# A change to a kernel

A Trainium2 kernel in raw Bass. Each change is traced through the code before it is run; then its result is given, and at the end why.

## The inputs

From the reference program:

~~~python
kernel_name = 'mk_sandwich_d2_jaxref_r8_c45b1c'
~~~

The reference program's inputs, by name, type and shape:

~~~text
L0_attn_X: float32 [2, 1024, 256]
L0_attn_Wq: float32 [256, 256]
L0_attn_bq: float32 [256]
L0_attn_Wk: float32 [256, 256]
L0_attn_bk: float32 [256]
L0_attn_Wv: float32 [256, 256]
L0_attn_bv: float32 [256]
L0_attn_Wo: float32 [256, 256]
L0_attn_bo: float32 [256]
L0_ffn_w_gate: int8 [256, 1024]
L0_ffn_w_up: int8 [256, 1024]
L0_ffn_w_down: int8 [1024, 256]
L0_ffn_s_gate: float32 [1024]
L0_ffn_s_up: float32 [1024]
L0_ffn_s_down: float32 [256]
L1_attn_W: float32 [256, 768]
L1_attn_b: float32 [768]
L1_ffn_w1: float32 [1024, 256]
L1_ffn_b1: float32 [1024]
L1_ffn_w2: float32 [256, 1024]
L1_ffn_b2: float32 [256]
~~~

## The kernel

This version passes the check below. Parts that the changes do not touch are left out, as marked.

~~~python
from contextlib import ExitStack
import numpy as np
from concourse import mybir
F32 = mybir.dt.float32
F16 = mybir.dt.float16
BF16 = mybir.dt.bfloat16
I8 = mybir.dt.int8
ALU = mybir.AluOpType
ACT = mybir.ActivationFunctionType
AX_X = mybir.AxisListType.X
P = 128
HEADS = 16
QUAD = 4
BANK = 512
EPS = 1e-5
QUANT_EPS = 1e-8
XS = 16.0
WS = 64.0
QS = 16.0
FS = 1.0 / 16.0
BIG = 3.0e38
TWICE_QQ = float(np.array([QS * QS] * 2, np.float16).view(np.float32)[0])
class Tally:
    def __init__(self, sem, step=1):
        self.sem, self.step, self.count, self.value = sem, step, 0, {}
    def mark(self, *key):
        self.count += self.step
        self.value[key] = self.count
def sandwich(nc, x_in, wq, wk, wv, wo, bqk, bv, bo, wg, wu, wd, sg, su, sd, w2, b2qkv, w1t, b1, w2t, b2, out):
    B, S, D = x_in.shape
    TOK = B * S
    NT = TOK // P
    CH = BANK
    TC = CH // P
    NC = TOK // CH
    CB = S // CH
    KC = D // P
    DH = D // HEADS
    INTER = 4 * wg.shape[1]
    FB = INTER // P
    NQ = HEADS // QUAD
    NQUADS = B * NQ
    KT = S // P
    NST = 3
    assert D == KC * P and DH * 8 == P and QUAD * 32 == P and CB == 2 and NC == 4
    whole = ExitStack()
    with whole:
        def sem(name):
            return whole.enter_context(nc.semaphore(name))
        def sb(stack, name, shape, dt):
            return stack.enter_context(nc.sbuf_tensor(name, shape, dt))
        def pb(stack, name, shape, dt):
            return stack.enter_context(nc.psum_tensor(name, shape, dt))
# ... lines 54 to 58 left out
        owed = sb(whole, "owed", [P, NT], F32)
        owes = sb(whole, "owes", [P, TC], F32)
# ... lines 61 to 78 left out
        stats_o = sb(whole, "stats_o", [P, TC, 6], F32)
        stats_x = sb(whole, "stats_x", [P, TC, 6], F32)
        mv_o = sb(whole, "mv_o", [P, TC, 2], F32)
        rstd_o = sb(whole, "rstd_o", [P, TC], F32)
        mv_x = sb(whole, "mv_x", [P, TC, 2], F32)
        rstd_x = sb(whole, "rstd_x", [P, TC], F32)
        scratch = nc.dram_tensor("qk_scratch", [HEADS, 4 * DH, TOK], F16, kind="Internal")
        den_scr = nc.dram_tensor("den_scratch", [NQUADS, QUAD, S], F32, kind="Internal")
        rec_scr = nc.dram_tensor("rec_scratch", [NQUADS, QUAD, S], F32, kind="Internal")
# ... lines 88 to 96 left out
        dve_step = sem("dve_step")
# ... lines 98 to 102 left out
        owed_done = sem("owed_done")
# ... lines 104 to 108 left out
        def then(engine, name, instruction):
            steps[name] += 1
            instruction.then_inc(step_sem[name], 1)
            engine.wait_ge(step_sem[name], steps[name])
        def ln_rows(dve, mv, stats, tiles):
            for i, t in enumerate(tiles):
                last = nc.vector.bn_stats(stats[:, i, :], t)
            then(dve, "dve", last)
            for i in range(len(tiles)):
                last = nc.vector.bn_aggr(mv[:, i, :], stats[:, i, :])
            return last
        life = ExitStack()
        VW = DH + 1
        assert (NQUADS - 1) % NST == 1
        LOADS = (((0, slice(0, 2 * DH)), (2 * DH, slice(0, DH))),
                 ((0, slice(2 * DH, 3 * DH)), (DH, slice(2 * DH, 4 * DH))))
        QK_ROWS, ROWS = 3 * DH, 3 * DH + 2
        HALF = P // 2
# ... lines 127 to 140 left out
        ps = pb(whole, "ps", [P, 8, BANK], F32)
        ph = ExitStack()
# ... lines 143 to 186 left out
        ph = ExitStack()
# ... lines 188 to 194 left out
        KINDS = [([(t, 0, 4)], (slice(t, t + 1), slice(0, 4))) for t in range(TC, KT)]
# ... lines 196 to 198 left out
        DIAGONAL = len(KINDS) - 2
        PAIRS = [(pair, kind) for pair in range(2) for kind in range(len(KINDS))]
        MAXES = 2 * len(PAIRS)
        assert sum(n for k in KINDS for _, _, n in k[0]) == KT * (KT + 1) // 2
        UNITS = [(c, j) for c in range(CB) for j in range(TC * (c + 1))]
        NU = len(UNITS)
        DIAGS = [u for u, (c, j) in enumerate(UNITS) if j >= TC * c]
        JOBS = [("q", 2, 3), ("v", 2, 1), ("q", 3, 0), ("q", 3, 1), ("v", 3, 0), ("q", 3, 2), ("q", 3, 3), ("v", 3, 1)]
        PIECES_AT = {job: (4 * n + 4, 4 * n + 6) for n, job in enumerate(JOBS)}
        PLAN = ((0, 2, 2), (0, 2, 0), (0, 2, 0), (0, 2, 0), (0, 2, 2), (0, 2, 2),
                (0, 2, 2), (0, 2, 2), (0, 2, 2), (0, 2, 0), (0, 2, 0), (0, 2, 0))
        assert sum(map(sum, PLAN)) == MAXES
        def pieces_by(n, slot):
            i, u = divmod(n, NU)
            return (i + 1) * MAXES + LEAD + sum(map(sum, PLAN[:u])) + sum(PLAN[u][:slot])
        LEAD = 8
        LAG = 2
        MAX_AT = 9
# ... lines 217 to 236 left out
        def width(u):
            c, j = UNITS[u]
            first = max(CH * c, P * j)
            return first, CH * (c + 1) - first
        def max_slot(i, n):
            return (i * (MAXES + 1) + n) % 3
        ph.close()
        life.close()
        ph = whole
        NH, NA = 6, 4
# ... lines 247 to 251 left out
        h32 = sb(ph, "h32", [P, NH, CH], F32)
        qt = sb(ph, "qt", [P, KC, TOK], F32)
        kt32 = sb(ph, "kt32", [P, 2, CH], F32)
        vt32 = sb(ph, "vt32", [P, 2, CH], F32)
        sums = sb(ph, "sums", [P, 3, KC, NC], F32)
        tot = sb(ph, "tot", [P, B, 3, KC], F32)
        sq_junk = sb(ph, "sq_junk", [P, CH], BF16)
        kv_junk = sb(ph, "kv_junk", [P, CH], BF16)
        ps_slot = [ps[:, 4 + 2 * i:6 + 2 * i, :].rearrange("p a n -> p (a n)") for i in range(2)]
        ps_blk = [ps[:, 2 * i:2 * i + 2, :] for i in range(2)]
        ORDER = []
        for word in (
                "WO:0.0 WO:0.1 WO:0.2 WO:0.3 STAT0:0 ADD0:0 LNS1:0 LNN1:0 TURN1:0 LOW1:0 WO:1.0 GU:0.0 WO:1.1 GU:0.1 "
# ... lines 265 to 271 left out
                "DOWN1:3.3 TURN2:1 QKV:0.2 QKV:1.0 QKV:1.1 QKV:1.2 LNN2:2 TURN2:2 LNS2:3 KV:1 LOW2:2 LNN2:3 QKV:2.0 "
                "BACK:0 FACTOR:0 STAT2:0 TURN2:3 LOW2:3 QKV:2.1 QKV:2.2 ADD2:0 QKV:3.0 KV:2 LNS3:0 BACK:1 STAT2:1 LNN3:0 "
                "QKV:3.1 KV:3 LOW3:0 ADD2:1 QKV:3.2 FACTOR:1 LNS3:1 TURN3:0 STAT2:2 UP:0.0 UP:0.1 LNN3:1 BACK:2 ADD2:2 "
                "UP:0.2 TURN3:1 LOW3:1 UP:0.3 BACK:3 LNS3:2 STAT2:3 UP:1.0 LNN3:2 UP:1.1 ADD2:3 UP:1.2 LNS3:3 LOW3:2 "
                "UP:1.3 TURN3:2 DOWN3:0.0 DOWN3:0.1 DOWN3:0.2 UP:2.0 DOWN3:0.3 LNN3:3 STAT3:0 ADD3:0 UP:2.1 TURN3:3 "
                "UP:2.2 UP:2.3 DOWN3:1.0 DOWN3:1.1 LOW3:3 DOWN3:1.2 UP:3.0 DOWN3:1.3 UP:3.1 DOWN3:2.0 STAT3:1 UP:3.2 "
                "UP:3.3 ADD3:1 DOWN3:2.1 DOWN3:2.2 DOWN3:2.3 DOWN3:3.0 STAT3:2 DOWN3:3.1 ADD3:2 DOWN3:3.2 "
                "DOWN3:3.3 STAT3:3.0 STAT3:3.1 ADD3:3.0 ADD3:3.1 ").split():
            kind, at = word.split(":")
            ORDER.append((kind, *(int(n) for n in at.split("."))))
        LAST = NU * (NQUADS - 1)
        EARLY_TILE = {LAST + u: i for i, u in enumerate((0, 1, 2, 3))}
        EARLY_TURN = LAST + 10
        FIRST, LATE = ORDER[:TC + 6], ORDER[TC + 6:]
        assert FIRST[0][0] == "WO" and FIRST[-2][0] == "TURN1"
        SLOTTED = ("WO", "TURN1", "DOWN1", "TURN2", "BACK", "TURN3", "DOWN3")
        TILED = ("WO", "DOWN1", "DOWN3")
        slot_use = {s[0:2]: n for n, s in enumerate(s for s in ORDER if s[0] in SLOTTED and s[2:] in ((), (0,)))}
        filled = {s[0:2]: n + 1 for n, s in enumerate(
            s for s in ORDER if s[0] in SLOTTED and s[2:] == ((TC - 1,) if s[0] in TILED else ()))}
        NPAIR = {"GU": FB, "QKV": 3, "UP": FB // 2}
        BLOCKED = [s for s in ORDER if s[0] in NPAIR]
        pair_use = {s: n for n, s in enumerate(BLOCKED)}
        def numbered(*kinds):
            return {s: n for n, s in enumerate(s for s in ORDER if s[0].rstrip("0123") in kinds)}
        outs, lns, turns = numbered("STAT"), numbered("LNN"), numbered("TURN")
        adds = {("STAT" + s[0][-1], *s[1:]): n + 1 for s, n in numbered("ADD").items()}
        def part_of(s):
            return slice(0, TC) if len(s) == 2 else slice(TC // 2 * s[2], TC // 2 * (s[2] + 1))
        HIDDEN = [(s[0], s[1], f) for s in BLOCKED if s[0] != "QKV"
                  for f in ((s[2],) if s[0] == "GU" else (2 * s[2], 2 * s[2] + 1))]
        hidden = {key: m for m, key in enumerate(HIDDEN)}
        hiddens = {s: n for n, s in enumerate(dict.fromkeys(key[0:2] for key in HIDDEN))}
        BEFORE = {"LNS1": "STAT0", "LNS2": "STAT1", "LNS3": "STAT2", "GU": "TURN1", "QKV": "TURN2", "UP": "TURN3",
                  "STAT0": "WO", "STAT1": "DOWN1", "STAT2": "BACK", "STAT3": "DOWN3", "DOWN1": "GU", "DOWN3": "UP"}
        slot_free = sem("slot_free")
        x_final = sem("x_final")
        used = {n: s for s, n in slot_use.items()}
        freed, last_reads = {}, 0
        for s in ORDER:
            if s[0] in ("ADD0", "ADD2"):
                freed[(BEFORE["STAT" + s[0][-1]], *s[1:])] = x_final, adds[("STAT" + s[0][-1], *s[1:])]
            elif s[0] in ("STAT1", "ADD3") or s[0].startswith("LOW"):
                last_reads += 1
                source = "TURN" + s[0][-1] if s[0].startswith("LOW") else BEFORE["STAT" + s[0][-1]]
                freed[(source, *s[1:])] = slot_free, last_reads
        down_made = {hiddens[(BEFORE[kind], c)]: made for (kind, c), made in filled.items() if kind.startswith("DOWN")}
        def with_lag(kind, lag):
            mine = [m for m, key in enumerate(HIDDEN) if key[0] == kind]
# ... lines 321 to 331 left out
        GATED = with_lag("GU", 1)
        HIGH = with_lag("GU", 1)
        LOW = with_lag("GU", 4) | with_lag("UP", 2)
        xn_turned = [filled[t] for t in turns]
        def high_half(engine, m):
            n = hiddens[HIDDEN[m][0:2]]
            engine.wait_ge(h32_done, m + 1)
            if n >= 2 and HIDDEN[m][2] == 0:
                engine.wait_ge(slot_made, down_made[n - 2])
            nc.scalar.activation(h_hi[:, n % 2, HIDDEN[m][2], :], h32[:, m % NH, :], ACT.Copy).then_inc(hi_done, 1)
        slot_made = sem("slot_made")
        pair_made = sem("pair_made")
        out_stats = sem("out_stats")
        out_rstd = sem("out_rstd")
# ... lines 346 to 352 left out
        lo_done = sem("lo_done")
        k_done = sem("k_done")
        q_done = sem("q_done")
        kv_done = sem("kv_done")
        factor_done = sem("factor_done")
        q_scaled = sem("q_scaled")
        half_made = sem("half_made")
        stored = sem("stored")
        pair_freed = {}
        for key, n in pair_use.items():
            kind, c, f = key
            if kind == "GU":
                pair_freed[n] = (h32_done, hidden[key] + 1)
# ... lines 366 to 369 left out
            else:
                pair_freed[n] = (kv_done, 2 * (c + 1))
        def slot_index(n):
            return 0 if n < 2 else n % 2
        def slot_of(s):
            return ps_slot[slot_index(slot_use[s[0:2]])]
        def pair_of(key):
            return ps_blk[pair_use[key] % 2]
        with nc.Block() as block:
            @block.sync
            def _(sp):
                def stacks(i, *which):
                    b, g = i // NQ, i % NQ
# ... lines 383 to 397 left out
                def max_rows(i):
                    sp.wait_ge(max_split, i + 1)
                    for r in range(2):
                        sp.dma_start(q_st[i % NST][QK_ROWS + r:P:HALF].rearrange("f p (t n) -> f (p t) n", n=P),
                                     max_hl[:, i % 2, r, :]).then_inc(max_rows_in[i % 2], 16)
                def store_den(i):
                    sp.wait_ge(o_copied, CB * (i + 1))
                    sp.dma_start(den_scr[i], o_sb[DH:P:32, i % 2, :]).then_inc(den_out, 16)
                def load_den(i):
                    sp.wait_ge(den_out, 16 * (i + 1))
                    sp.dma_start(den[:, i % 2, :], den_scr[i].rearrange("h (a b) -> (h a) b", b=32)).then_inc(den_in, 16)
                def spread_den(i):
                    sp.wait_ge(rec_done, i + 1)
                    sp.dma_start(rec_scr[i].rearrange("h (a b) -> (h a) b", b=32), den[:, i % 2, :]).then_inc(rec_out, 16)
                    sp.wait_ge(rec_out, 16 * (i + 1))
                    if i >= 2:
                        sp.wait_ge(attn_done, i - 1)
                    for h in range(QUAD):
                        sp.dma_start(rec_b[32 * h:32 * h + 32, i % 2, :],
                                     rec_scr[i, h, :].partition_broadcast(32)).then_inc(rec_in[i % 2], 16)
                def gather(i):
                    sp.wait_ge(attn_done, i + 1)
                    b, g = divmod(i, NQ)
                    for h in range(QUAD):
                        k, row = divmod((QUAD * g + h) * DH, P)
                        sp.dma_start(attn[row:row + DH, k, b * S:(b + 1) * S], o_sb[32 * h:32 * h + DH, i % 2, :])\
                            .then_inc(attn_in[i % 2], 16)
                def load_x(c):
                    src = x_in.rearrange("b (n p) d -> p (b n) d", p=P)[:, TC * c:TC * (c + 1), :]
                    sp.dma_start(x[:, TC * c:TC * (c + 1), :], src).then_inc(x_loaded[c], 16)
                def store_qk(c, blocks):
                    for u in blocks:
                        m = u // 2
                        heads = scratch[m * P // DH:(m + 1) * P // DH, :, c * CH:(c + 1) * CH]
                        for a, made in ((2 * (u % 2), qk_hi), (2 * (u % 2) + 1, qk_lo)):
                            sp.wait_ge(made, 4 * c + u + 1)
                            sp.dma_start(heads[:, a * DH:(a + 1) * DH, :], qk16[:, c % 2, a, m, :]).then_inc(qk_stored[c][m], 16)
# ... lines 435 to 488 left out
            def _(pe):
                def take_slot(s):
                    n = slot_use[s[0:2]]
                    if n == 0:
                        pe.wait_ge(max_out, NQUADS)
                        pe.wait_ge(max_read, NQUADS * MAXES)
                    elif n == 3:
                        pe.wait_ge(o_copied, CB * NQUADS)
                    else:
                        pe.wait_ge(*freed[used[n - 1 if n <= 2 else n - 2]])
                    return slot_of(s)
                def take_pair(key):
                    if pair_use[key] >= 2:
                        pe.wait_ge(*pair_freed[pair_use[key] - 2])
                    elif pair_use[key] == 0:
                        pe.wait_ge(exp_done, 2 * NU * NQUADS)
                    return pair_of(key)
                def blocks(s, halves):
                    par = turns[(BEFORE[s[0]], s[1])] % 2
                    ps = take_pair(s)
                    for i, (terms, col) in enumerate(halves):
                        cols = slice(col * P, (col + 1) * P)
                        jobs = [(w, r, k) for k in range(KC) for w, r in terms]
                        for j, (w, r, k) in enumerate(jobs):
                            last = nc.tensor.matmul(ps[:, i, :], w[:, k, cols], r[:, par, k, :],
                                                    start=j == 0, stop=j == len(jobs) - 1)
                    last.then_inc(pair_made, 1)
# ... lines 516 to 531 left out
                def stage(s):
# ... lines 533 to 543 left out
                    elif kind in ("GU", "UP", "QKV"):
                        f = s[2]
                        if f == 0:
                            pe.wait_ge(*freed[(BEFORE[kind], c)])
                        if kind == "GU":
                            blocks(s, [([(w, xt_hi), (w, xt_lo)], f) for w in (wg16, wu16)])
# ... lines 550 to 553 left out
                    elif kind in ("DOWN1", "DOWN3"):
                        n, w = hiddens[(BEFORE[kind], c)], wd16 if kind == "DOWN1" else w2_16
                        if s[2] == 0:
                            take_slot(s)
                            pe.wait_ge(lo_done, FB * (n + 1))
                            pe.wait_ge(hi_done, FB * (n + 1))
                        i = s[2]
                        to = slot_of(s)[:, i * D:(i + 1) * D]
                        if kind == "DOWN3":
                            nc.tensor.matmul(to, add3[:], bias3[:, 1, :], start=True, stop=False)
                        for f in range(FB):
                            for h in (h_hi, h_lo):
                                last = nc.tensor.matmul(to, h[:, n % 2, f, i * P:(i + 1) * P], w[:, f, :],
                                                        start=kind == "DOWN1" and f == 0 and h is h_hi,
                                                        stop=f == FB - 1 and h is h_lo)
                        if s == ("DOWN3", NC - 1, TC // 2 - 1):
                            last.then_inc(half_made, 1)
                        if i == TC - 1:
                            last.then_inc(slot_made, 1)
                    elif kind == "BACK":
                        ps = take_slot(s)
                        pe.wait_ge(q_scaled, c // CB + 1)
                        for i in range(TC):
# ... lines 577 to 580 left out
                def masks(out, half):
                    rows = slice(half * HALF, (half + 1) * HALF)
                    at = half * HALF
                    lower, upper = out[:], out.rearrange("p (b n) -> p b n", n=P)[:, :, HALF:]
                    return ((lower, pick[rows, HALF:HALF + P], behind[rows, :, at:at + P]),
                            (upper, pick[rows, 0:P], behind[rows, :, at:at + HALF]))
# ... lines 587 to 619 left out
                def turn_max(i):
                    pe.wait_ge(max_full, i + 1)
                    nc.tensor.transpose(ps_m[0:QUAD * KT, max_slot(i, MAXES), 0:P],
                                        rowmax[:, i % 2].rearrange("p h t -> p (h t)"), ident[:]).then_inc(max_turned, 1)
# ... lines 624 to 661 left out
                def pieces(stop):
                    start, stop = issued[0], min(stop, NQUADS * MAXES)
                    issued[0] = max(start, stop)
                    for m in range(start, stop, 2):
                        i, k = divmod(m, MAXES)
                        piece_pair(i, k)
                        if k == 0 and i:
                            turn_max(i - 1)
                    if start < NQUADS * MAXES <= stop:
                        turn_max(NQUADS - 1)
                def turn(c):
                    pe.wait_ge(xn_done, c + 1)
                    pe.wait_ge(consts, 3)
                    if c >= 1:
                        pe.wait_ge(xt_lo_done, c)
                    for i in range(TC):
                        for k in range(KC):
                            last = nc.tensor.transpose(ps_t[:, k, i * P:(i + 1) * P], xn[:, c % 2, i, k * P:(k + 1) * P],
                                                       ident[:])
                    last.then_inc(turned, 1)
# ... lines 682 to 747 left out
            def _(act):
                sc = 1.0 / (XS * WS)
                def stage(s):
                    kind, c = s[0:2]
                    if kind.startswith("TURN"):
# ... lines 753 to 756 left out
                        nc.scalar.activation(xt_hi[:, turns[s] % 2].rearrange("p k n -> p (k n)"), slot_of(s),
                                             ACT.Copy).then_inc(turn_hi, 1)
                    elif kind == "GU":
                        f, m = s[2], hidden[s]
# ... lines 761 to 766 left out
                        nc.scalar.activation(act_out[:, m % NA, :], pair_of(s)[:, 0, :], ACT.Silu,
                                             scale=sg_sb[:, f:f + 1]).then_inc(silu_done, 1)
                    elif kind == "UP":
                        act.wait_ge(pair_made, pair_use[s] + 1)
                        for f in (2 * s[2], 2 * s[2] + 1):
# ... lines 772 to 774 left out
                            nc.scalar.activation(h32[:, m % NH, :], src, ACT.Gelu,
                                                 bias=b1_sb[:, f:f + 1], scale=1.0 / XS).then_inc(h32_done, 1)
                            if f == 0:
                                act.wait_ge(slot_made, down_made[n - 2])
                            nc.scalar.activation(h_hi[:, n % 2, f, :], src, ACT.Gelu,
                                                 bias=b1_sb[:, f:f + 1], scale=1.0 / XS).then_inc(hi_done, 1)
                    elif kind == "QKV" and s[2] < 2:
                        f = s[2]
                        act.wait_ge(pair_made, pair_use[s] + 1)
                        for i in range(2):
# ... lines 785 to 788 left out
                            else:
                                if c >= 1:
                                    act.wait_ge(kv_done, 2 * (c - 1) + i + 1)
                                nc.scalar.activation(kt32[:, i, :], src, ACT.Identity, bias=bias, scale=sc).then_inc(k_done, 1)
                            if 4 * c + 2 * f + i:
                                act.wait_ge(q_done, 4 * c + 2 * f + i)
                            nc.scalar.activation(sq_junk[:], src, ACT.Square, bias=bias, scale=sc,
                                                 accum_out=sums[:, f, i, c:c + 1]).then_inc(q_done, 1)
                    if kind in ("GU", "DOWN1"):
                        for m in HIGH.get(s, ()):
                            high_half(act, m)
                def scale_max(i):
                    act.wait_ge(max_turned, i + 1)
                    if i:
                        act.wait_ge(max_split, i)
                    nc.scalar.activation(max_scaled[:], ps_m[0:QUAD * KT, max_slot(i, MAXES), 0:P], ACT.Copy,
                                         scale=-1.0 / (QS * QS)).then_inc(max_out, 1)
                def copy_out(n):
                    i, c = divmod(n, CB)
                    act.wait_ge(pv_done, i * NU + (TC if c == 0 else NU))
                    if i >= 2 and c == 0:
                        act.wait_ge(attn_in[i % 2], 16 * QUAD * (i // 2))
                    nc.scalar.activation(o_sb[:, i % 2, c * CH:(c + 1) * CH], ps_o, ACT.Copy).then_inc(o_copied, 1)
                for n, w in enumerate((wq, wk, wv)):
                    act.dma_start(w0f[:, :, n * D:(n + 1) * D], w.rearrange("(k p) n -> p k n", p=P)).then_inc(qkv_w_loaded, 16)
                act.dma_start(bqk_sb[:], bqk).then_inc(bqk_loaded, 16)
                act.dma_start(bv_b[:], bv.partition_broadcast(P)).then_inc(bqk_loaded, 16)
                act.wait_ge(qkv_w_loaded, 48)
                nc.scalar.activation(w0_hi[:], w0f, ACT.Copy, scale=WS).then_inc(w0_hi_done, 1)
                def high(c):
                    act.wait_ge(turned, c + 1)
                    if c >= 2:
                        act.wait_ge(v_made, 2 * (c - 1))
                        act.wait_ge(qk_made, 4 * (c - 1))
                    nc.scalar.activation(xt_hi0[:, c % 2], ps_t, ACT.Copy).then_inc(xt_hi_done, 1)
                def weight_sum(i):
                    act.wait_ge(tern_loaded, 32)
                    then(act, "act", nc.scalar.activation(below[:], w12f[:, i, :], ACT.Abs, accum_out=wsum[:, i:i + 1]))
                def widen(n, dst):
                    act.wait_ge(i8_loaded, 48)
                    nc.scalar.activation(dst[:].rearrange("p a b -> p (a b)"), i8[:, n, :], ACT.Copy).then_inc(i8_cast, 1)
                high(0)
                act.wait_ge(bq_done, 1)
                for c in range(NC):
                    for u in range(4):
# ... lines 834 to 837 left out
                        nc.scalar.activation(t32[:, n % 2, :], ps_q[u % 2], ACT.Identity,
                                             bias=bqk16[:, 2 * a + m:2 * a + m + 1], scale=QS / (XS * WS)).then_inc(qk_t32, 1)
                        act.wait_ge(qk_t32, n + 1)
                        if c >= 2:
# ... lines 842 to 857 left out
                act.wait_ge(wsum_all, 1)
                nc.scalar.activation(thr[:, 0, :], ps_w, ACT.Copy, scale=1.0 / (D * INTER)).then_inc(wsum_done, 1)
                for c in range(2, NC):
                    for m in range(KC):
# ... lines 862 to 864 left out
                for i in range(NQUADS):
                    for u in range(NU):
# ... lines 867 to 872 left out
                        for pair in range(2):
                            act.wait_ge(scores_made, 2 * n + pair + 1)
                            nc.scalar.activation(probs[:, n % 3, 2 * pair:2 * pair + 2, 0:w], ps_s[:, pair, :, 0:w],
                                                 ACT.Exp, scale=0.25 / (QS * QS)).then_inc(exp_done, 1)
                        if n == EARLY_TURN:
                            stage(FIRST[-2])
# ... lines 879 to 885 left out
            def _(pool):
                def rstd(var, dst, scale, done):
                    then(pool, "pool", nc.gpsimd.tensor_scalar(dst, var, EPS, None, ALU.add))
                    last = nc.gpsimd.tensor_tensor(dst, dst, minus_half[:, 0:dst.shape[1]], ALU.pow)
                    if scale != 1.0:
                        then(pool, "pool", last)
                        last = nc.gpsimd.tensor_scalar(dst, dst, scale, None, ALU.mult)
                    last.then_inc(done, 1)
                def stage(s):
                    kind, c = s[0:2]
                    if kind == "NORM":
                        normalise(NQUADS - 1)
                    elif kind.startswith("STAT"):
                        pool.wait_ge(out_stats, outs[s] + 1)
                        rstd(mv_o[:, part_of(s), 1], rstd_o[:, part_of(s)], 1.0, out_rstd)
                        if kind != "STAT3":
                            pool.wait_ge(out_rstd, outs[s] + 1)
                            tiles = slice(TC * c, TC * (c + 1))
                            then(pool, "pool", nc.gpsimd.tensor_tensor(owes[:], mv_o[:, :, 0], rstd_o[:], ALU.mult))
                            nc.gpsimd.tensor_tensor(owed[:, tiles], owed[:, tiles], owes[:], ALU.add).then_inc(owed_done, 1)
                            pool.wait_ge(owed_done, outs[s] + 1)
                    elif kind.startswith("LNS"):
                        pool.wait_ge(x_stats, lns[("LNN" + kind[-1], c)] + 1)
                        rstd(mv_x[:, :, 1], rstd_x[:], XS, x_rstd)
                    elif kind == "FACTOR":
                        b = c
                        pool.wait_ge(q_done, 4 * CB * (b + 1))
# ... lines 913 to 917 left out
                        then(pool, "pool", nc.gpsimd.tensor_tensor(t[:, 2], t[:, 2], t[:, 1], ALU.mult))
                        nc.gpsimd.tensor_tensor(t[:, 2], t[:, 2], t[:, 0], ALU.mult).then_inc(factor_done, 1)
                    for m in LOW.get(s, ()):
                        n, f = hiddens[HIDDEN[m][0:2]], HIDDEN[m][2]
# ... lines 922 to 924 left out
                        nc.gpsimd.tensor_tensor(h_lo[:, n % 2, f, :], h32[:, m % NH, :], h_hi[:, n % 2, f, :],
                                                ALU.subtract).then_inc(lo_done, 1)
                def normalise(i):
                    pool.wait_ge(rec_in[i % 2], 16 * QUAD * (i // 2 + 1))
                    pool.wait_ge(o_copied, CB * (i + 1))
                    nc.gpsimd.tensor_tensor(o_sb[:, i % 2, :], o_sb[:, i % 2, :], rec_b[:, i % 2, :], ALU.mult).then_inc(attn_done, 1)
                then(pool, "pool", nc.gpsimd.memset(ident[:], 0.0))
                nc.gpsimd.affine_select(out=ident[:], in_=ident[:], compare_op=ALU.not_equal, fill=1.0,
# ... lines 933 to 943 left out
                def rstd_of(c):
                    pool.wait_ge(stats_done, c + 1)
                    if c >= 2:
                        pool.wait_ge(xn_done, c - 1)
                    r = rstd0[:, c % 2, :]
                    then(pool, "pool", nc.gpsimd.tensor_scalar(r, mv0[:, c % 2, :, 1], EPS, None, ALU.add))
                    then(pool, "pool", nc.gpsimd.tensor_tensor(r, r, minus_half[:, 0:TC], ALU.pow))
                    nc.gpsimd.tensor_scalar(r, r, XS, None, ALU.mult).then_inc(rstd_done, 1)
# ... lines 952 to 965 left out
                def bias_parts(n, b):
                    rest = below[:, 0:4 * D].bitcast(F32).rearrange("p (n d) -> p n d", n=2)
                    then(pool, "pool", nc.gpsimd.tensor_copy(bias3[:, n, :], b[:]))
                    then(pool, "pool", nc.gpsimd.tensor_tensor(rest[:, n, :], b[:], bias3[:, n, :], ALU.subtract))
                    then(pool, "pool", nc.gpsimd.tensor_copy(bias3[32:64, n, :], rest[32:64, n, :]))
                    then(pool, "pool", nc.gpsimd.tensor_copy(bias3[64:96, n, :], rest[64:96, n, :]))
                    then(pool, "pool", nc.gpsimd.tensor_tensor(rest[64:96, n, :], rest[64:96, n, :], bias3[64:96, n, :],
                                                               ALU.subtract))
                    nc.gpsimd.tensor_copy(bias3[64:96, n, :], rest[64:96, n, :]).then_inc(bias_made, 1)
                    pool.wait_ge(bias_made, n + 1)
# ... lines 976 to 997 left out
                then(pool, "pool", nc.gpsimd.tensor_scalar(thr[:, 1, :], thr[:, 0, :], -0.5, None, ALU.mult))
                nc.gpsimd.tensor_scalar(thr[:, 0, :], thr[:, 0, :], 0.5, None, ALU.mult).then_inc(thr_made, 1)
                def split_max(i):
                    pool.wait_ge(max_out, i + 1)
                    if i >= 2:
                        pool.wait_ge(max_rows_in[i % 2], 32 * (i // 2))
                    hi, lo = max_hl[:, i % 2, 0, :], max_hl[:, i % 2, 1, :]
                    then(pool, "pool", nc.gpsimd.tensor_copy(hi, max_scaled[:]))
                    nc.gpsimd.tensor_tensor(lo, max_scaled[:], hi, ALU.subtract).then_inc(max_split, 1)
                    pool.wait_ge(max_split, i + 1)
                split_max(0)
                for i in range(NQUADS):
                    for k, u in enumerate(DIAGS):
                        n = i * NU + u
                        if i == 0 and k == TC:
                            pool.wait_ge(wl_hi_done, 1)
                            then(pool, "pool", nc.gpsimd.tensor_scalar(wlf[:], wlf[:], WS, None, ALU.mult))
                            nc.gpsimd.tensor_tensor(wl_lo[:], wlf[:], wl_hi[:], ALU.subtract).then_inc(wl_lo_done, 1)
                        if u == MAX_AT and i + 1 < NQUADS:
                            split_max(i + 1)
# ... lines 1018 to 1029 left out
            def _(dve):
                def stage(s):
                    kind, c = s[0:2]
                    tiles = range(TC * c, TC * (c + 1))
                    if kind == "RECIP":
                        reciprocals(NQUADS - 1)
                    elif kind.startswith("STAT"):
                        source = (BEFORE[kind], c)
                        src = slot_of(source).rearrange("p (i d) -> p i d", d=D)
                        part = part_of(s)
                        if s[2:] == (0,):
                            dve.wait_ge(half_made, 1)
                        else:
                            dve.wait_ge(slot_made, filled[source])
                        if outs[s]:
                            dve.wait_ge(x_final, outs[s] - (s[2:] == (1,)))
                        if outs[s]:
                            dve.wait_ge(owed_done, min(outs[s], 3 * NC))
                        src = src[:, part]
                        if kind == "STAT1":
                            row = sd_b[:].unsqueeze(1).broadcast_to([P, TC, D])
                            nc.vector.tensor_tensor(y[:], src, row, ALU.mult).then_inc(slot_free, 1)
                            dve.wait_ge(*freed[source])
                            src = y
                        ln_rows(dve, mv_o[:, part], stats_o[:, part], [src[:, i, :] for i in range(part.stop - part.start)])\
                            .then_inc(out_stats, 1)
                    elif kind.startswith("ADD"):
                        stat = ("STAT" + kind[-1], *s[1:])
                        source = (BEFORE[stat[0]], *s[1:])
                        part = part_of(s)
                        src = y if kind == "ADD1" else slot_of(source[0:2]).rearrange("p (i d) -> p i d", d=D)
                        dve.wait_ge(out_rstd, outs[stat] + 1)
                        dve.wait_ge(out_stats, outs[stat] + 1)
                        if kind == "ADD3":
                            for i in range(part.start, part.stop):
                                last = nc.vector.tensor_scalar(y[:, i, :], src[:, i, :], mv_o[:, i, 0:1], rstd_o[:, i:i + 1],
                                                               ALU.subtract, ALU.mult)
                            last.then_inc(slot_free, 1)
                            dve.wait_ge(*freed[source])
                            dve.wait_ge(owed_done, 3 * NC)
                            for i in range(part.start, part.stop):
                                t = TC * c + i
                                last = nc.vector.scalar_tensor_tensor(x[:, t, :], x[:, t, :], owed[:, t:t + 1], y[:, i, :],
                                                                      ALU.subtract, ALU.add)
                            last.then_inc(x_final, 1)
                        else:
                            for i in range(TC):
                                t = TC * c + i
                                last = nc.vector.scalar_tensor_tensor(x[:, t, :], src[:, i, :], rstd_o[:, i:i + 1], x[:, t, :],
                                                                      ALU.mult, ALU.add)
                            last.then_inc(x_final, 1)
                    elif kind.startswith("LNS"):
                        dve.wait_ge(x_final, adds[(BEFORE[kind], c)])
                        ln_rows(dve, mv_x, stats_x, [x[:, t, :] for t in tiles]).then_inc(x_stats, 1)
                    elif kind.startswith("LNN"):
                        dve.wait_ge(x_rstd, lns[s] + 1)
# ... lines 1086 to 1092 left out
                    elif kind.startswith("LOW"):
# ... lines 1094 to 1096 left out
                        nc.vector.tensor_tensor(xt_lo[:, par].rearrange("p k n -> p (k n)"), slot_of(turn),
                                                xt_hi[:, par].rearrange("p k n -> p (k n)"), ALU.subtract).then_inc(slot_free, 1)
                    elif kind == "KV":
                        v_blocks = ("QKV", c, 2)
# ... lines 1101 to 1126 left out
                def maxima(i, n):
                    pair, kind = PAIRS[n // 2]
                    h, (blocks, (tiles, slots)) = 2 * (n % 2) + pair, KINDS[kind]
                    dve.wait_ge(max_made, i * MAXES + n + 1)
                    if i == 0 and n == 0:
                        dve.wait_ge(masks_made, 1)
                    dst = parts[:, i % 2, h, tiles, slots]
                    src = ps_m[:, max_slot(i, n), :].rearrange("p (a b k) -> p a b k", a=dst.shape[1], b=dst.shape[2])
                    nc.vector.tensor_reduce(dst, src, axis=AX_X, op=ALU.max).then_inc(max_read, 1)
                def finish_max(i):
                    dve.wait_ge(max_read, MAXES * (i + 1))
                    if i >= 2:
                        dve.wait_ge(max_turned, i - 1)
                    nc.vector.tensor_reduce(rowmax[:, i % 2], parts[:, i % 2], axis=AX_X, op=ALU.max).then_inc(max_full, 1)
                def reciprocals(i):
                    dve.wait_ge(den_in, 16 * (i + 1))
                    nc.vector.reciprocal(den[:, i % 2, :], den[:, i % 2, :]).then_inc(rec_done, 1)
                def ternary(n):
                    if n == 0:
                        dve.wait_ge(tern_loaded, 32)
                        dve.wait_ge(thr_made, 1)
                        dve.wait_ge(act_step, 2)
                        dve.wait_ge(bias_made, 2)
                    then(dve, "dve", nc.vector.tensor_scalar(below[:], w12f[:, n, :], thr[:, 1, n:n + 1], None, ALU.is_lt))
                    then(dve, "dve", nc.vector.scalar_tensor_tensor(
                        (w1_16, w2_16)[n][:].rearrange("p a b -> p (a b)"), w12f[:, n, :], thr[:, 0, n:n + 1], below[:],
                        ALU.is_gt, ALU.subtract))
                def ln(c):
                    dve.wait_ge(x_loaded[c], 16)
                    if c >= 2:
                        dve.wait_ge(rstd_done, c - 1)
                        dve.wait_ge(stats_done, c)
                    ln_rows(dve, mv0[:, c % 2], stats0, [x[:, TC * c + i, :] for i in range(TC)]).then_inc(stats_done, 1)
                def normalise(c):
                    dve.wait_ge(rstd_done, c + 1)
                    dve.wait_ge(stats_done, c + 1)
                    if c >= 2:
                        dve.wait_ge(turned, c - 1)
                    for i in range(TC):
                        last = nc.vector.tensor_scalar(xn[:, c % 2, i, :], x[:, TC * c + i, :], mv0[:, c % 2, i, 0:1],
                                                       rstd0[:, c % 2, i:i + 1], ALU.subtract, ALU.mult)
                    last.then_inc(xn_done, 1)
                def low(c):
                    dve.wait_ge(xt_hi_done, c + 1)
                    if c >= 2:
                        dve.wait_ge(v_made, 2 * (c - 1))
                        dve.wait_ge(qk_made, 4 * (c - 1))
                    nc.vector.tensor_tensor(xt_lo0[:, c % 2], ps_t, xt_hi0[:, c % 2], ALU.subtract).then_inc(xt_lo_done, 1)
                def copy_v(c, half):
                    dve.wait_ge(v_made, 2 * c + half + 1)
                    if c == 0:
                        dve.wait_ge(bqk_loaded, 32)
                    for i in range(2):
                        last = nc.vector.scalar_tensor_tensor(
                            v_aug[:, TC * c + 2 * half + i, 0:HEADS * VW].rearrange("p (h e) -> p h e", e=VW)[:, :, 0:DH],
                            ps_v[:, i, :].rearrange("p (h d) -> p h d", d=DH),
                            1.0 / (XS * WS), bv_b[:].rearrange("p (h d) -> p h d", d=DH), ALU.mult, ALU.add)
                    last.then_inc(v_done, 1)
# ... lines 1185 to 1224 left out
def kernel(**inputs):
# ... lines 1226 to 1230 left out
    def columns(v):
        return np.ascontiguousarray(v.reshape(-1, 128).T)
    def words(v):
        return np.ascontiguousarray(v).view(np.int32)
# ... lines 1235 to 1246 left out
    for name, v in arrays.items():
        v = np.ascontiguousarray(v)
        fed[f"in_{name}"] = v
        args.append(nc.dram_tensor(f"in_{name}", list(v.shape), mb.dt.from_np(v.dtype), kind="ExternalInput").ap())
    shape = a["L0_attn_X"].shape
    out = nc.dram_tensor("out_x", list(shape), mb.dt.float32, kind="ExternalOutput").ap()
# ... lines 1253 to 1255 left out
~~~

## The check

Each version is built for the chip and then run in the instruction-level simulator with its race detector on. The run must end, and the outputs must be finite and agree with the reference within bounds. A version can fail by a data race, a semaphore race, a deadlock, NaN or inf, wrong values, a read of memory that it has not written, or a refusal by the build. The simulator fills memory that was never written with NaN and refuses most reads of bytes that still belong to an earlier tile. The race detector takes semaphore waits and drains, with what follows from them, as order. Queue order serves between TensorE's matmuls and transposes, except in the row-tile case below; on another engine it does not order a compute instruction's write after an earlier compute instruction's read, whatever the distance. It also counts as data races, when nothing orders them, two engines on one PSUM bank and 32-partition quadrant, reads included; two matmuls from different row tiles of one tiling mode into one bank and quadrant; and two Pool instructions in which different Q7 cores both read or both write the same 16 partitions, the cores being counted from each operand's start partition. A wait on an engine's compute instruction covers its earlier compute instructions. Most reads of SBUF or PSUM bytes last written under another tensor's name are refused, padding included.

## Change 1, to the kernel above

~~~diff
--- before.py
+++ after.py
@@ -255,6 +255,10 @@
         vt32 = sb(ph, "vt32", [P, 2, CH], F32)
         sums = sb(ph, "sums", [P, 3, KC, NC], F32)
         tot = sb(ph, "tot", [P, B, 3, KC], F32)
+        y_l = sb(ph, "y_l", [P, TC, D], F32)
+        stats_l = sb(ph, "stats_l", [P, TC, 6], F32)
+        mv_l = sb(ph, "mv_l", [P, TC, 2], F32)
+        rstd_l = sb(ph, "rstd_l", [P, TC], F32)
         sq_junk = sb(ph, "sq_junk", [P, CH], BF16)
         kv_junk = sb(ph, "kv_junk", [P, CH], BF16)
         ps_slot = [ps[:, 4 + 2 * i:6 + 2 * i, :].rearrange("p a n -> p (a n)") for i in range(2)]
@@ -275,8 +279,8 @@
                 "UP:0.2 TURN3:1 LOW3:1 UP:0.3 BACK:3 LNS3:2 STAT2:3 UP:1.0 LNN3:2 UP:1.1 ADD2:3 UP:1.2 LNS3:3 LOW3:2 "
                 "UP:1.3 TURN3:2 DOWN3:0.0 DOWN3:0.1 DOWN3:0.2 UP:2.0 DOWN3:0.3 LNN3:3 STAT3:0 ADD3:0 UP:2.1 TURN3:3 "
                 "UP:2.2 UP:2.3 DOWN3:1.0 DOWN3:1.1 LOW3:3 DOWN3:1.2 UP:3.0 DOWN3:1.3 UP:3.1 DOWN3:2.0 STAT3:1 UP:3.2 "
-                "UP:3.3 ADD3:1 DOWN3:2.1 DOWN3:2.2 DOWN3:2.3 DOWN3:3.0 STAT3:2 DOWN3:3.1 ADD3:2 DOWN3:3.2 "
-                "DOWN3:3.3 STAT3:3.0 STAT3:3.1 ADD3:3.0 ADD3:3.1 ").split():
+                "UP:3.3 ADD3:1 DOWN3:2.1 DOWN3:2.2 DOWN3:2.3 DOWN3:3.0 STAT3:2 DOWN3:3.1 DOWN3:3.2 "
+                "DOWN3:3.3 STAT3:3.0 ADD3:2 STAT3:3.1 STAT3:3.2 ADD3:3.0 ADD3:3.1 ADD3:3.2 ").split():
             kind, at = word.split(":")
             ORDER.append((kind, *(int(n) for n in at.split("."))))
         LAST = NU * (NQUADS - 1)
@@ -294,10 +298,17 @@
         pair_use = {s: n for n, s in enumerate(BLOCKED)}
         def numbered(*kinds):
             return {s: n for n, s in enumerate(s for s in ORDER if s[0].rstrip("0123") in kinds)}
+        PARTS = (slice(0, 2), slice(2, 3), slice(3, 4))
         outs, lns, turns = numbered("STAT"), numbered("LNN"), numbered("TURN")
         adds = {("STAT" + s[0][-1], *s[1:]): n + 1 for s, n in numbered("ADD").items()}
         def part_of(s):
-            return slice(0, TC) if len(s) == 2 else slice(TC // 2 * s[2], TC // 2 * (s[2] + 1))
+            return slice(0, TC) if len(s) == 2 else PARTS[s[2]]
+        LATE_ADDS = [s for s in ORDER if s[0] == "ADD3" and s[1] >= NC // 2]
+        scaled = {("STAT3", *s[1:]): n + 1 for n, s in enumerate(LATE_ADDS)}
+        def moments(s):
+            return (stats_o, mv_o, rstd_o) if len(s) == 2 else (stats_l, mv_l, rstd_l)
+        def scaled_in(s):
+            return y if len(s) == 2 else y_l
         HIDDEN = [(s[0], s[1], f) for s in BLOCKED if s[0] != "QKV"
                   for f in ((s[2],) if s[0] == "GU" else (2 * s[2], 2 * s[2] + 1))]
         hidden = {key: m for m, key in enumerate(HIDDEN)}
@@ -311,7 +322,7 @@
         for s in ORDER:
             if s[0] in ("ADD0", "ADD2"):
                 freed[(BEFORE["STAT" + s[0][-1]], *s[1:])] = x_final, adds[("STAT" + s[0][-1], *s[1:])]
-            elif s[0] in ("STAT1", "ADD3") or s[0].startswith("LOW"):
+            elif s[0] == "STAT1" or s[0] == "ADD3" and s not in LATE_ADDS or s[0].startswith("LOW"):
                 last_reads += 1
                 source = "TURN" + s[0][-1] if s[0].startswith("LOW") else BEFORE["STAT" + s[0][-1]]
                 freed[(source, *s[1:])] = slot_free, last_reads
@@ -356,7 +367,8 @@
         kv_done = sem("kv_done")
         factor_done = sem("factor_done")
         q_scaled = sem("q_scaled")
-        half_made = sem("half_made")
+        part_made = sem("part_made")
+        y_made = sem("y_made")
         stored = sem("stored")
         pair_freed = {}
         for key, n in pair_use.items():
@@ -373,6 +385,10 @@
             return 0 if n < 2 else n % 2
         def slot_of(s):
             return ps_slot[slot_index(slot_use[s[0:2]])]
+        def tile_of(source, i):
+            if source == ("DOWN3", NC - 1) and i == TC - 1:
+                return ps[:, 0, 0:D]
+            return slot_of(source)[:, i * D:(i + 1) * D]
         def pair_of(key):
             return ps_blk[pair_use[key] % 2]
         with nc.Block() as block:
@@ -558,7 +574,7 @@
                             pe.wait_ge(lo_done, FB * (n + 1))
                             pe.wait_ge(hi_done, FB * (n + 1))
                         i = s[2]
-                        to = slot_of(s)[:, i * D:(i + 1) * D]
+                        to = tile_of((kind, c), i)
                         if kind == "DOWN3":
                             nc.tensor.matmul(to, add3[:], bias3[:, 1, :], start=True, stop=False)
                         for f in range(FB):
@@ -566,8 +582,8 @@
                                 last = nc.tensor.matmul(to, h[:, n % 2, f, i * P:(i + 1) * P], w[:, f, :],
                                                         start=kind == "DOWN1" and f == 0 and h is h_hi,
                                                         stop=f == FB - 1 and h is h_lo)
-                        if s == ("DOWN3", NC - 1, TC // 2 - 1):
-                            last.then_inc(half_made, 1)
+                        if s[0:2] == ("DOWN3", NC - 1) and i + 1 in [part.stop for part in PARTS[:-1]]:
+                            last.then_inc(part_made, 1)
                         if i == TC - 1:
                             last.then_inc(slot_made, 1)
                     elif kind == "BACK":
@@ -794,6 +810,16 @@
                                 act.wait_ge(q_done, 4 * c + 2 * f + i)
                             nc.scalar.activation(sq_junk[:], src, ACT.Square, bias=bias, scale=sc,
                                                  accum_out=sums[:, f, i, c:c + 1]).then_inc(q_done, 1)
+                    elif s in LATE_ADDS:
+                        stat = ("STAT3", *s[1:])
+                        rstd = moments(s)[2]
+                        act.wait_ge(out_rstd, outs[stat] + 1)
+                        if len(s) == 2:
+                            act.wait_ge(x_final, adds[("STAT3", c - 1)])
+                        for i in range(part_of(s).start, part_of(s).stop):
+                            last = nc.scalar.activation(scaled_in(s)[:, i, :], tile_of(("DOWN3", c), i), ACT.Copy,
+                                                        scale=rstd[:, i:i + 1])
+                        last.then_inc(y_made, 1)
                     if kind in ("GU", "DOWN1"):
                         for m in HIGH.get(s, ()):
                             high_half(act, m)
@@ -896,14 +922,16 @@
                     if kind == "NORM":
                         normalise(NQUADS - 1)
                     elif kind.startswith("STAT"):
+                        _, mv, dst = moments(s)
+                        part = part_of(s)
                         pool.wait_ge(out_stats, outs[s] + 1)
-                        rstd(mv_o[:, part_of(s), 1], rstd_o[:, part_of(s)], 1.0, out_rstd)
-                        if kind != "STAT3":
+                        rstd(mv[:, part, 1], dst[:, part], 1.0, out_rstd)
+                        if kind != "STAT3" or s in scaled:
                             pool.wait_ge(out_rstd, outs[s] + 1)
-                            tiles = slice(TC * c, TC * (c + 1))
-                            then(pool, "pool", nc.gpsimd.tensor_tensor(owes[:], mv_o[:, :, 0], rstd_o[:], ALU.mult))
-                            nc.gpsimd.tensor_tensor(owed[:, tiles], owed[:, tiles], owes[:], ALU.add).then_inc(owed_done, 1)
-                            pool.wait_ge(owed_done, outs[s] + 1)
+                            tiles = slice(TC * c + part.start, TC * c + part.stop)
+                            then(pool, "pool", nc.gpsimd.tensor_tensor(owes[:, part], mv[:, part, 0], dst[:, part], ALU.mult))
+                            nc.gpsimd.tensor_tensor(owed[:, tiles], owed[:, tiles], owes[:, part], ALU.add).then_inc(owed_done, 1)
+                            pool.wait_ge(owed_done, 3 * NC + scaled[s] if s in scaled else outs[s] + 1)
                     elif kind.startswith("LNS"):
                         pool.wait_ge(x_stats, lns[("LNN" + kind[-1], c)] + 1)
                         rstd(mv_x[:, :, 1], rstd_x[:], XS, x_rstd)
@@ -1035,23 +1063,23 @@
                         reciprocals(NQUADS - 1)
                     elif kind.startswith("STAT"):
                         source = (BEFORE[kind], c)
-                        src = slot_of(source).rearrange("p (i d) -> p i d", d=D)
                         part = part_of(s)
-                        if s[2:] == (0,):
-                            dve.wait_ge(half_made, 1)
+                        stats, mv, _ = moments(s)
+                        if len(s) == 3 and s[2] + 1 < len(PARTS):
+                            dve.wait_ge(part_made, s[2] + 1)
                         else:
                             dve.wait_ge(slot_made, filled[source])
-                        if outs[s]:
-                            dve.wait_ge(x_final, outs[s] - (s[2:] == (1,)))
-                        if outs[s]:
+                        if outs[s] and len(s) == 2:
+                            dve.wait_ge(x_final, outs[s])
                             dve.wait_ge(owed_done, min(outs[s], 3 * NC))
-                        src = src[:, part]
+                        src = [tile_of(source, i) for i in range(part.start, part.stop)]
                         if kind == "STAT1":
                             row = sd_b[:].unsqueeze(1).broadcast_to([P, TC, D])
-                            nc.vector.tensor_tensor(y[:], src, row, ALU.mult).then_inc(slot_free, 1)
+                            nc.vector.tensor_tensor(y[:], slot_of(source).rearrange("p (i d) -> p i d", d=D), row,
+                                                    ALU.mult).then_inc(slot_free, 1)
                             dve.wait_ge(*freed[source])
-                            src = y
-                        ln_rows(dve, mv_o[:, part], stats_o[:, part], [src[:, i, :] for i in range(part.stop - part.start)])\
+                            src = [y[:, i, :] for i in range(TC)]
+                        ln_rows(dve, mv[:, part], stats[:, part], src)\
                             .then_inc(out_stats, 1)
                     elif kind.startswith("ADD"):
                         stat = ("STAT" + kind[-1], *s[1:])
@@ -1061,15 +1089,19 @@
                         dve.wait_ge(out_rstd, outs[stat] + 1)
                         dve.wait_ge(out_stats, outs[stat] + 1)
                         if kind == "ADD3":
-                            for i in range(part.start, part.stop):
-                                last = nc.vector.tensor_scalar(y[:, i, :], src[:, i, :], mv_o[:, i, 0:1], rstd_o[:, i:i + 1],
-                                                               ALU.subtract, ALU.mult)
-                            last.then_inc(slot_free, 1)
-                            dve.wait_ge(*freed[source])
-                            dve.wait_ge(owed_done, 3 * NC)
+                            if s in LATE_ADDS:
+                                dve.wait_ge(y_made, scaled[stat])
+                                dve.wait_ge(owed_done, 3 * NC + scaled[stat])
+                            else:
+                                for i in range(TC):
+                                    last = nc.vector.tensor_scalar(y[:, i, :], src[:, i, :], mv_o[:, i, 0:1], rstd_o[:, i:i + 1],
+                                                                   ALU.subtract, ALU.mult)
+                                last.then_inc(slot_free, 1)
+                                dve.wait_ge(*freed[source])
+                                dve.wait_ge(owed_done, 3 * NC)
                             for i in range(part.start, part.stop):
                                 t = TC * c + i
-                                last = nc.vector.scalar_tensor_tensor(x[:, t, :], x[:, t, :], owed[:, t:t + 1], y[:, i, :],
+                                last = nc.vector.scalar_tensor_tensor(x[:, t, :], x[:, t, :], owed[:, t:t + 1], scaled_in(s)[:, i, :],
                                                                       ALU.subtract, ALU.add)
                             last.then_inc(x_final, 1)
                         else:
~~~

### Trace

1. Hunks in order.
 - Allocation: `y_l`, `stats_l`, `mv_l`, `rstd_l` go in after `tot`, so `sq_junk` and `kv_junk` shift up.
 - ORDER tail: `ADD3:2` moves behind `STAT3:3.0`; chunk 3 gets three STAT and three ADD parts.
 - `PARTS`, `part_of`, `LATE_ADDS`, `scaled`, `moments`, `scaled_in` are new or altered.
 - `freed`: late ADD3 entries leave the `slot_free` count.
 - Semaphores: `half_made` becomes `part_made`; `y_made` is added.
 - `tile_of`: tile 3 of ("DOWN3", 3) moves to `ps[:, 0, 0:D]`, bank 0.
 - PE: writes through `tile_of`, increments `part_made` at tiles 1 and 2.
 - ACT: new branch scaling PSUM into `y` or `y_l`.
 - Pool: STAT uses the moment sets and extends `owed` for late STAT3.
 - DVE STAT: new waits and a list of tiles. DVE ADD3: late parts read `y`/`y_l`.

2. Numbers. `UP:c.0` to `UP:c.3` gives FB = 8, so INTER = 1024, D = 256, TC = 4, NC = 4. A tile is 1 KiB of PSUM; a slot is two banks. `outs`: STAT0 to STAT2 take 0 to 11, STAT3:0 is 12, STAT3:1 13, STAT3:2 14, and parts 3.0, 3.1, 3.2 are 15, 16, 17. `adds` for ADD3:0, 1, 2 are 13, 14, 15, then 16, 17, 18. `LATE_ADDS` has four entries, so `scaled` is 1 to 4 in the order of the STATs.

3. Space. The additions are 4096 + 96 + 32 + 16 = 4240 bytes per partition. The other tensors are mostly left out, so the total cannot be formed. Growth is small against roughly 208 KiB.

4. Do the shifted or new bytes collide with earlier tenants? They lie in space released by `ph.close()` and `life.close()`. `sq_junk` is first written at QKV:0.0, after WO, the first MLP and TURN2, whose inputs come through the attention gathers. The new tensors are first written near the end, after all of that. The old tenants' own lines are partly left out. What is printed orders the attention before these writes: `take_pair` waits `exp_done` for all units, and `take_slot` waits `o_copied`. Each new tensor is written in the columns it is later read: `stats_l` by bn_stats, `mv_l` by bn_aggr, `rstd_l` by Pool, `y_l` by ACT.

5. Slots. Seven kinds times four makes 28 uses. DOWN3:1, DOWN3:2, DOWN3:3 are 25, 26, 27, on slots 1, 0, 1. DOWN3:3 waits `freed[used[25]]`, that is DOWN3:1, released by the non-late ADD3:1 through `slot_free`. DOWN3:2 waits on use 24, TURN3:3, released by LOW3:3. Is a missing late `freed` key ever looked up? The largest index is 25, and the DVE lookup sits in the non-late branch. `last_reads` still counts exactly DVE's `slot_free` increments, in ORDER order. No lookup fails.

6. Is bank 0 free when PE writes DOWN3:3.3? BLOCKED has 32 + 12 + 16 = 60 entries; UP:3.0 to UP:3.3 are 56 to 59, so UP:3.2 is the last user of block 0 (banks 0 and 1). Its readers are ACT's two Gelu per f. DOWN3:3.0 waits `hi_done` ≥ `FB * (n + 1)` = 64 with n = 7, which includes the h_hi Gelu of every UP:3 half; the h32 Gelu is earlier on that engine and covered. UP:3.3 uses banks 2 and 3. Tile 3 begins with the bias matmul at `start=True`, and the Trainium skill says that clears the bank's written-bits over the written quadrants, so no old sum survives. Closed by the `hi_done` wait.

7. Bank conflicts at the tail. DOWN3:3 has tiles 0, 1 in bank 6, tile 2 in bank 7, tile 3 in bank 0.
 - `part_made` reaches 1 after tile 1 and 2 after tile 2; `slot_made` comes after tile 3. STAT3:3.0 waits 1, 3.1 waits 2, 3.2 takes the else branch on `slot_made`.
 - While DVE reads bank 6, PE writes 7 or 0; while DVE reads 7, PE writes 0.
 - ACT ADD3:2 reads banks 4, 5 after `out_rstd` 15, which follows DVE's STAT3:2 reads; DVE is then on 6.
 - ACT ADD3:3.0 reads 6 after `out_rstd` 16; DVE may be on 7 or 0. ADD3:3.1 reads 7 after 17, ADD3:3.2 reads 0 after 18, each after the same part's bn_stats.
 - Part boundaries coincide with bank boundaries, so no two engines share a bank.

8. ACT operands. Input fp32 PSUM [P, 256], output fp32 SBUF, scale a [P, 1] fp32 SBUF column; the Trainium skill allows scale as a per-partition pointer, and GU's Silu already takes `sg_sb[:, f:f+1]`. `Copy` with a pointer scale is not itself shown in the printed code; the skill states the affine for ACTIVATE generally, and notes separate operand handling for Copy without forbidding this. A small doubt stays about the builder. The local name `rstd` shadows nothing in ACT.

9. `y` reuse. ACT ADD3:2 overwrites `y`, last read by DVE in ADD3:1. ACT waits `x_final` ≥ `adds[("STAT3", 1)]` = 14, incremented by the last of those reads. `y_l` parts 0:2, 2:3, 3:4 are disjoint, so they need no such wait. DVE waits `y_made` 1, 2, 3, 4 in ACT's issue order; all increments come from one engine.

10. Pool. STAT3:2: `out_stats` ≥ 15, rstd, `out_rstd` to 15, wait 15, owes, owed, `owed_done` to 13; the wait `3 * NC + 1` = 13 agrees. Parts give 14, 15, 16. `owes[:, part]` is rewritten only after that wait. Does Pool's write of `owed` hit a DVE read? ADD3:2 reads columns 8 to 11 after 13; Pool then writes 12, 13, 14, 15. Disjoint columns. `minus_half[:, 0:1]` fits a one-column part.

11. Removed waits in DVE STAT. Parts no longer wait on `x_final` or `owed_done`. They guarded reuse of `stats_o`, `mv_o`, `rstd_o`; parts use the `_l` set, in disjoint columns, once each. STAT3:2 still waits `x_final` 14 and `owed_done` 12, covering ADD3:1's reads. `rstd_o`, read by ACT for ADD3:2, is not rewritten afterwards. `then` in `ln_rows` still separates bn_stats from bn_aggr.

12. Values. Old: x − owed + (src − μ)·r. New: x − (owed + μ·r) + src·r. Pool adds μ·r once per late tile and DVE waits for it. The same result up to fp32 rounding.

13. Deadlock. DVE tail: STAT3:2, STAT3:3.0, ADD3:2, STAT3:3.1, 3.2, ADD3:3.0 to 3.2. ACT's ADD3:2 needs only Pool after STAT3:2 and ADD3:1. PE needs nothing from ADD3:2 or later. Pool follows `out_stats` in the same order. No cycle.

14. Output stores lie in left-out lines. They must follow the three ADD3 parts; `adds` is derived from ORDER and `part_of` takes its slices from `PARTS`, but the loop itself is unseen, as are the engines' outer loops. The verdict does not rest on them.

15. Weighing. No fault was found. The riskiest access is tile 3 in bank 0, closed by `pe.wait_ge(hi_done, FB * (n + 1))`; next is ACT's overwrite of `y`, closed by the `x_final` wait. Remaining doubt is Copy with a pointer scale and the unseen store loop. The forecast is a pass.

Verdict before the run: it passes the check (chance of passing: 86 in 100).

### Result

The version passed the check. It also gave the right result on a Trainium2 chip.

## Why change 1 passed

A near version failed with a data race:

~~~text
PsumBankConflict: PSUM bank conflict (core 0): DVE READ(ps) and the earlier PE WRITE(ps) both use PSUM bank 7, partitions 0-31, and nothing orders them: the earlier instruction is PE instruction #3001 and engine DVE is only synchronized with PE instructions through #2984.
Prior Instruction I-4136 :  PE Matmult out=[dt.float32@ps_set+3840:[[4096, 128], [1, 256]]] in=[dt.float16@w2_16_set+1792:[[2048, 128], [1, 256]], dt.float16@h_lo_set+8064:[[8192, 128], [1, 128]]] start_tensor_calc=False stop_tensor_calc=True tile_size=(128, 128) tile_position=(0, 0)  update:S[slot_made]++1
[cut]
~~~

From that version to this one (the hunks that bear on the fault; one other is left out):

~~~diff
--- before.py
+++ after.py
@@ -386,4 +386,8 @@
         def slot_of(s):
             return ps_slot[slot_index(slot_use[s[0:2]])]
+        def tile_of(source, i):
+            if source == ("DOWN3", NC - 1) and i == TC - 1:
+                return ps[:, 0, 0:D]
+            return slot_of(source)[:, i * D:(i + 1) * D]
         def pair_of(key):
             return ps_blk[pair_use[key] % 2]
@@ -571,5 +575,5 @@
                             pe.wait_ge(hi_done, FB * (n + 1))
                         i = s[2]
-                        to = slot_of(s)[:, i * D:(i + 1) * D]
+                        to = tile_of((kind, c), i)
                         if kind == "DOWN3":
                             nc.tensor.matmul(to, add3[:], bias3[:, 1, :], start=True, stop=False)
@@ -809,10 +813,11 @@
                     elif s in LATE_ADDS:
                         stat = ("STAT3", *s[1:])
-                        rstd, src = moments(s)[2], slot_of(("DOWN3", c)).rearrange("p (i d) -> p i d", d=D)
+                        rstd = moments(s)[2]
                         act.wait_ge(out_rstd, outs[stat] + 1)
                         if len(s) == 2:
                             act.wait_ge(x_final, adds[("STAT3", c - 1)])
                         for i in range(part_of(s).start, part_of(s).stop):
-                            last = nc.scalar.activation(scaled_in(s)[:, i, :], src[:, i, :], ACT.Copy, scale=rstd[:, i:i + 1])
+                            last = nc.scalar.activation(scaled_in(s)[:, i, :], tile_of(("DOWN3", c), i), ACT.Copy,
+                                                        scale=rstd[:, i:i + 1])
                         last.then_inc(y_made, 1)
                     if kind in ("GU", "DOWN1"):
@@ -1069,11 +1073,12 @@
                             dve.wait_ge(x_final, outs[s])
                             dve.wait_ge(owed_done, min(outs[s], 3 * NC))
-                        src = src[:, part]
+                        src = [tile_of(source, i) for i in range(part.start, part.stop)]
                         if kind == "STAT1":
                             row = sd_b[:].unsqueeze(1).broadcast_to([P, TC, D])
-                            nc.vector.tensor_tensor(y[:], src, row, ALU.mult).then_inc(slot_free, 1)
+                            nc.vector.tensor_tensor(y[:], slot_of(source).rearrange("p (i d) -> p i d", d=D), row,
+                                                    ALU.mult).then_inc(slot_free, 1)
                             dve.wait_ge(*freed[source])
-                            src = y
-                        ln_rows(dve, mv[:, part], stats[:, part], [src[:, i, :] for i in range(part.stop - part.start)])\
+                            src = [y[:, i, :] for i in range(TC)]
+                        ln_rows(dve, mv[:, part], stats[:, part], src)\
                             .then_inc(out_stats, 1)
                     elif kind.startswith("ADD"):
~~~

The weak place is STAT3:3.1, which starts on `part_made` at 2 while PE is still making the last tile of DOWN3:3. In the slot, tiles 0 and 1 fill bank 6 and tile 2 the first half of bank 7. Tile 3 would be the second half of bank 7.

`return ps[:, 0, 0:D]` moves tile 3 to bank 0, and `to = tile_of((kind, c), i)` and both readers follow it. Parts then end where banks end.

The near version kept tile 3 in the slot. Its message names a PE write at `ps_set+3840`, the second half of bank 7, with `update:S[slot_made]`: the last matmul of tile 3. Tile 3 takes 17 matmuls, one bias and 16 products, and 3001 − 2984 = 17. So #2984 is likely tile 2's last, the one carrying `part_made`. The DVE read is not named; likely it is STAT3:3.1's `bn_stats` on tile 2. Disjoint columns do not help.

The rule is in the message and on the Trainium skill's PSUM page: two engines on one bank and quadrant need an order. The page measures a hardware error for it; the near version on a chip is not run.

The earlier kernel was protected because its second part waited for `slot_made`. Bank 0 is free by `pe.wait_ge(hi_done, FB * (n + 1))`, 64 here.

The trace in hindsight. The forecast was right. Step 7 decided it: tile 2 in bank 7, tile 3 in bank 0, and "Part boundaries coincide with bank boundaries"; the near version's message is what happens without that. Step 6 supports it: 32 + 12 + 16 = 60 blocks, UP:3.2 at 58 on block 0, and a wait for 64. Step 15 ranked the freeing of bank 0 first, where the near version broke on the split itself. The pass settles step 8's doubt over Copy with a pointer scale, in the simulator and, by the right result, on the chip. Steps 4 and 14 rested partly on left-out lines.

To carry over. When a reader of PSUM is released after part of a tile group, check that the tiles still being written lie in other banks than the released ones, and that the bank taken instead has had its last reader waited for.
